# A change to a kernel

A Trainium2 kernel in Tile for eight cores. Each change is traced through the code before it is run; then its result is given, and at the end why.

## The inputs

From the reference program:

~~~python
kernel_name = 'mk_rec_standalone_d1_rec_9f20fc'
def setup_float32(seed: int = 0):
    np.random.seed(seed)
    _w = jnp.asarray
    def _rec_inputs():
        import jax
        import jax.numpy as jnp
        _rk = jax.random.key(0)
        r_sparse_embedding = -9.29491e-06 + 0.100016 * jax.random.normal(jax.random.fold_in(_rk, 1), (1024, 39, 64), jnp.float32)
        return r_sparse_embedding
    r_sparse_embedding = _rec_inputs()
    def _L0_rec_setup():
        import jax, jax.numpy as jnp
        import numpy as np
        B, F, E = (2048, 39, 64)
        HID = [64, 64, 64]
        def _cin_layer(Xk, X0, W, b):
            O = W.shape[0]
            Hk, Fdim = (Xk.shape[1], X0.shape[1])
            Wr = W.reshape(O, Hk, Fdim)
            return jnp.einsum('bhe,bfe,ohf->boe', Xk, X0, Wr) + b[None, :, None]
        key = jax.random.key(0)
        ks = jax.random.split(key, 10)
        x = jax.random.normal(ks[0], (B, F, E), dtype=jnp.float32) * 0.1
        in0, in12 = (F * F, F * HID[0])
        W0 = jax.random.normal(ks[1], (HID[0], in0), dtype=jnp.float32) * 0.02
        b0 = jnp.zeros((HID[0],), dtype=jnp.float32)
        W1 = jax.random.normal(ks[2], (HID[1], in12), dtype=jnp.float32) * 0.02
        b1 = jnp.zeros((HID[1],), dtype=jnp.float32)
        W2 = jax.random.normal(ks[3], (HID[2], in12), dtype=jnp.float32) * 0.02
        b2 = jnp.zeros((HID[2],), dtype=jnp.float32)
        fc_w = jax.random.normal(ks[4], (1, sum(HID)), dtype=jnp.float32) * 0.05
        fc_b = jnp.zeros((1,), dtype=jnp.float32)
        return {'sparse_embedding': x, 'W0': W0, 'b0': b0, 'W1': W1, 'b1': b1, 'W2': W2, 'b2': b2, 'fc_w': fc_w, 'fc_b': fc_b}
    _L0_rec_all = _L0_rec_setup()
    _L0_rec_in = {k: v for k, v in _L0_rec_all.items() if k in ('W0', 'b0', 'W1', 'b1', 'W2', 'b2', 'fc_w', 'fc_b', )}
    del _L0_rec_all
    return {
        "r_sparse_embedding": r_sparse_embedding,
        "L0_rec_W0": _L0_rec_in["W0"],
        "L0_rec_b0": _L0_rec_in["b0"],
        "L0_rec_W1": _L0_rec_in["W1"],
        "L0_rec_b1": _L0_rec_in["b1"],
        "L0_rec_W2": _L0_rec_in["W2"],
        "L0_rec_b2": _L0_rec_in["b2"],
        "L0_rec_fc_w": _L0_rec_in["fc_w"],
        "L0_rec_fc_b": _L0_rec_in["fc_b"],
    }
def setup_inputs():
    return {k: jnp.asarray(v).astype(jnp.bfloat16) for k, v in setup_float32(0).items()}
~~~

## The kernel

This version passes the check below.

~~~python
import concourse.bass as bass
from concourse import mybir
from concourse.masks import make_identity
BF = mybir.dt.bfloat16
F32 = mybir.dt.float32
MUL = mybir.AluOpType.mult
ADD = mybir.AluOpType.add
AF = mybir.ActivationFunctionType
AX = mybir.AxisListType
F, E, H = 39, 64, 64
NB = 128
N = NB * E
NC = 8
W = N // NC
HW = W // 2
SH = [(0, 0, 0), (22, 28, 34), (7, 16, 25), (3, 18, 33)]
PAIRS = [(0, 1), (0, 2), (0, 3), (1, 2), (1, 3), (2, 3)]
XR = 78
R3 = 3 * F
def input_shard_spec():
    return {"r_sparse_embedding": (("core_a", "core_b", "hbm"), None, None)}
def kernel(tc, ins, outs):
    nc = tc.nc
    x = ins["r_sparse_embedding"]
    W0, W1, W2 = ins["L0_rec_W0"], ins["L0_rec_W1"], ins["L0_rec_W2"]
    b0, b1, b2 = ins["L0_rec_b0"], ins["L0_rec_b1"], ins["L0_rec_b2"]
    fcw_d, fcb_d = ins["L0_rec_fc_w"], ins["L0_rec_fc_b"]
    out = outs[0]
    xv = x.rearrange("b f e -> f b e")
    xd = nc.dram_tensor("xd", [XR, N], BF)
    xdt = xd[:].tensor
    def xrows(first, step, stacks, c0, cols):
        return bass.AP(tensor=xdt, offset=first * N + c0, ap=[[step * N, stacks], [N, F], [1, cols]])
    with (
        tc.sbuf_pool(name="const", bufs=1) as cp,
        tc.sbuf_pool(name="res", bufs=1) as rp,
        tc.sbuf_pool(name="work", bufs=3) as wp,
        tc.psum_pool(name="ps", bufs=7) as pp,
        tc.psum_pool(name="pf", bufs=1) as pf,
    ):
        w0f = cp.tile([H, F * F], BF, name="w0f")
        nc.scalar.dma_start(out=w0f[:], in_=W0[:, :])
        w2f = cp.tile([H, H * F], BF, name="w2f")
        nc.scalar.dma_start(out=w2f[:], in_=W2[:, :])
        w1f = cp.tile([H, H * F], BF, name="w1f")
        nc.scalar.dma_start(out=w1f[:], in_=W1[:, :])
        fcw = cp.tile([H, 3], BF, name="fcw")
        nc.gpsimd.dma_start(out=fcw[:], in_=fcw_d[:, :].rearrange("a (l o) -> o (a l)", o=H), allow_slow_non_contiguous=True)
        bv = cp.tile([H, 3], BF, name="bv")
        for i, b in enumerate((b0, b1, b2)):
            nc.gpsimd.dma_start(out=bv[:, i : i + 1], in_=b[:].unsqueeze(1))
        fcb = cp.tile([1, 1], BF, name="fcb")
        nc.gpsimd.dma_start(out=fcb[:], in_=fcb_d[:].unsqueeze(1))
        ident = cp.tile([128, 128], BF, name="ident")
        make_identity(nc, ident[:])
        identf = cp.tile([128, 128], F32, name="identf")
        nc.vector.tensor_copy(identf[:], ident[:])
        sel = cp.tile([128, 2], BF, name="sel")
        nc.vector.memset(sel[:], 0.0)
        nc.vector.memset(sel[0:64, 0:1], 1.0)
        nc.vector.memset(sel[64:128, 1:2], 1.0)
        self_ = cp.tile([128, 2], F32, name="self_")
        nc.vector.tensor_copy(self_[:], sel[:])
        warm = cp.tile([1, 2], F32, name="warm")
        nc.scalar.activation(warm[0:1, 0:1], self_[0:1, 0:1], AF.Square)
        T, Y, V = [], [], []
        for c in range(NC):
            T.append(rp.tile([R3, 4, W], BF, name=f"T{c}"))
            Y.append(rp.tile([118, W], BF, name=f"Y{c}"))
            V.append(rp.tile([F, W], BF, name=f"V{c}"))
        for c in range(NC):
            nc.gpsimd.memset(Y[c][96:118, :], 1.0)
        nb = W // E
        for c in range(NC):
            c0 = c * W
            xc = xv[:, c * nb : (c + 1) * nb, :]
            t = T[c]
            if c == 0:
                nc.sync.dma_start(out=xd[0:F, c0 : c0 + W].rearrange("f (b e) -> f b e", e=E), in_=xc)
                nc.sync.dma_start(out=xd[F : 2 * F, c0 : c0 + W].rearrange("f (b e) -> f b e", e=E), in_=xc)
                nc.sync.dma_start(out=t[:, 0, :], in_=xrows(0, 0, 3, c0, W))
            else:
                nc.sync.dma_start(out=t[0:F, 0, :].rearrange("f (b e) -> f b e", e=E), in_=xc)
                src = t[0:F, 0, :]
                pitch = src.ap[0][0]
                nc.sync.dma_start(
                    out=bass.AP(tensor=xdt, offset=c0, ap=[[N, F], [F * N, 2], [1, W]]),
                    in_=bass.AP(tensor=src.tensor, offset=src.offset, ap=[[pitch, F], [0, 2], [1, W]]),
                )
                nc.sync.dma_start(out=t[F:R3, 0, :], in_=xrows(0, 0, 2, c0, W))
            for i in (1, 2, 3):
                s = SH[i]
                nc.sync.dma_start(out=t[:, i, :], in_=xrows(s[0], s[1] - s[0], 3, c0, W))
            nc.sync.dma_start(out=V[c][:], in_=xd[13 : 13 + F, c0 : c0 + W])
            nc.sync.dma_start(out=Y[c][39:64, :], in_=xd[0:25, c0 : c0 + W])
            nc.sync.dma_start(out=Y[c][103:117, :], in_=xd[25:39, c0 : c0 + W])
        xn = cp.tile([NB, F, E], BF, name="xn")
        nc.sync.dma_start(out=xn[:], in_=x[:, :, :])
        def pack(S, PW, L, lin, name):
            st = S[:].tensor
            pitch = S[:].ap[0][0]
            o0 = S[:].offset
            nc.vector.tensor_copy(S[:, 39:58, 0:39], S[:, 0:19, 0:39])
            D = cp.tile([H, 19, 77], BF, name="D" + name)
            nc.vector.tensor_tensor(
                D[:, :, 0:39],
                bass.AP(tensor=st, offset=o0 + 1, ap=[[pitch, H], [1, 19], [60, 39]]),
                bass.AP(tensor=st, offset=o0 + 59, ap=[[pitch, H], [59, 19], [60, 39]]),
                ADD,
            )
            nc.vector.tensor_copy(D[:, :, 39:77], D[:, :, 0:38])
            n = 0
            for t, (i, k) in enumerate(PAIRS):
                for j in range(3):
                    d = (SH[k][j] - SH[i][j]) % F
                    a = SH[i][j] % F
                    if d > 19:
                        d, a = F - d, SH[k][j] % F
                    dst, srcv = PW[:, t, F * j : F * j + F], D[:, d - 1, a : a + F]
                    if n % 3 == 0:
                        nc.scalar.copy(dst, srcv)
                    else:
                        nc.vector.tensor_copy(dst, srcv)
                    n += 1
            nc.vector.tensor_copy(PW[:, 6, 0:39], D[:, 12, 0:39])
            nc.vector.tensor_copy(
                PW[:, 6, 64:103], bass.AP(tensor=st, offset=o0, ap=[[pitch, H], [60, 39]])
            )
            if lin:
                nc.vector.tensor_copy(PW[:, 6, 39:64], S[:, 0:25, 58])
                nc.vector.tensor_copy(PW[:, 6, 103:117], S[:, 25:39, 58])
            ps = pp.tile([128, 7, H], BF, name="pw" + name, tag="a")
            for t in range(7):
                rows = 118 if t == 6 else R3
                nc.tensor.transpose(ps[0:rows, t, :], PW[:, t, 0:rows], ident[0:H, 0:H])
            nc.vector.tensor_copy(L[0:R3, 0:6, :], ps[0:R3, 0:6, :])
            nc.vector.tensor_copy(L[:, 6, :], ps[0:118, 6, :])
        PWq = cp.tile([H, 7, 128], BF, name="PWq")
        PWr = cp.tile([H, 7, 128], BF, name="PWr")
        nc.vector.memset(PWq[:], 0.0)
        nc.vector.memset(PWr[:], 0.0)
        Lq = cp.tile([118, 7, H], BF, name="Lq")
        Lr = cp.tile([118, 7, H], BF, name="Lr")
        Sq = cp.tile([H, 58, 59], BF, name="Sq")
        w0v = w0f[:].rearrange("o (f g) -> o f g", g=F)
        nc.vector.tensor_copy(Sq[:, 0:39, 0:39], w0v)
        nc.vector.tensor_copy(Sq[:, 0:39, 39:58], w0v[:, :, 0:19])
        nc.vector.tensor_copy(PWq[:, 6, 117:118], bv[:, 0:1])
        pack(Sq, PWq, Lq, False, "q")
        vt = pp.tile([F, H], F32, name="vt", tag="a")
        for h in range(H):
            nc.tensor.matmul(vt[:, h : h + 1], lhsT=w2f[:, F * h : F * h + F], rhs=fcw[:, 2:3], start=True, stop=True)
        vts = cp.tile([F, H], BF, name="vts")
        nc.vector.tensor_copy(vts[:], vt[:])
        vp = pp.tile([H, F], BF, name="vp", tag="a")
        nc.tensor.transpose(vp[:], vts[:], ident[0:F, 0:F])
        Vx = cp.tile([H, 59], BF, name="Vx")
        nc.vector.tensor_copy(Vx[:, 0:39], vp[:])
        nc.vector.tensor_copy(Vx[:, 39:58], vp[:, 0:19])
        nc.vector.tensor_copy(Vx[:, 58:59], fcw[:, 1:2])
        w1t = cp.tile([H, F, H], BF, name="w1t")
        w1v = w1f[:].rearrange("h (k f) -> h f k", f=F)
        nc.scalar.copy(w1t[:, 0:20, :], w1v[:, 0:20, :])
        nc.vector.tensor_copy(w1t[:, 20:39, :], w1v[:, 20:39, :])
        Sr = cp.tile([H, 58, 59], BF, name="Sr")
        for g in range(5):
            n = min(8, F - 8 * g)
            qp = pp.tile([H, 8, 59], F32, name=f"qp{g}", tag="a")
            for i in range(n):
                nc.tensor.matmul(qp[:, i, :], lhsT=w1t[:, 8 * g + i, :], rhs=Vx[:], start=True, stop=True)
            if g % 2:
                nc.scalar.copy(Sr[:, 8 * g : 8 * g + n, :], qp[:, 0:n, :])
            else:
                nc.vector.tensor_copy(Sr[:, 8 * g : 8 * g + n, :], qp[:, 0:n, :])
        nc.vector.tensor_copy(PWr[:, 6, 117:118], fcw[:, 0:1])
        pack(Sr, PWr, Lr, True, "r")
        b1r = cp.tile([H, 128], BF, name="b1r")
        nc.vector.tensor_copy(b1r[:], bv[:, 1:2].to_broadcast([H, 128]))
        cb = pp.tile([128, F], F32, name="cb", tag="a")
        nc.tensor.matmul(cb[:], lhsT=b1r[:], rhs=Vx[:, 0:39], start=True, stop=True)
        cbs = cp.tile([128, F], F32, name="cbs")
        nc.vector.tensor_copy(cbs[:], cb[:])
        kp = pp.tile([1, 1], F32, name="kp", tag="a")
        nc.tensor.matmul(kp[:], lhsT=bv[:, 1:2], rhs=fcw[:, 1:2], start=True, stop=False)
        nc.tensor.matmul(kp[:], lhsT=bv[:, 2:3], rhs=fcw[:, 2:3], start=False, stop=True)
        fcbf = cp.tile([1, 1], F32, name="fcbf")
        nc.vector.tensor_copy(fcbf[:], fcb[:])
        kst = cp.tile([1, 1], F32, name="kst")
        nc.vector.tensor_scalar(kst[:], kp[:], float(E), fcbf[0:1, 0:1], MUL, ADD)
        fin = pf.tile([128, 64], F32, name="fin")
        for c in range(NC):
            t = T[c]
            P = wp.tile([R3, 6, W], BF, name="P")
            for n, (i, k) in enumerate(PAIRS):
                nc.vector.tensor_tensor(P[:, n, :], t[:, i, :], t[:, k, :], MUL)
            nc.gpsimd.tensor_tensor(Y[c][0:F, :], t[0:F, 0, :], V[c][:], MUL)
            nc.scalar.activation(Y[c][64:103, :], t[0:F, 0, :], AF.Square)
            sb = []
            for nm, L in (("q", Lq), ("r", Lr)):
                ps = pp.tile([128, HW], F32, name="m" + nm, tag="a")
                for n in range(7):
                    for hf in range(2):
                        cs = slice(hf * HW, hf * HW + HW)
                        if n < 6:
                            lhsT, rhs = L[0:R3, n, :], P[:, n, cs]
                        else:
                            lhsT, rhs = L[:, 6, :], Y[c][:, cs]
                        nc.tensor.matmul(ps[64 * hf : 64 * hf + 64, :], lhsT=lhsT, rhs=rhs, start=n == 0, stop=n == 6)
                s = wp.tile([128, HW], BF, name="s" + nm)
                nc.scalar.copy(s[:], ps[:])
                sb.append(s)
            pr = wp.tile([128, HW], BF, name="pr")
            eng = nc.gpsimd if c < NC - 1 else nc.vector
            eng.tensor_tensor(pr[:], sb[0][:], sb[1][:], MUL)
            for k in range(HW // 128):
                nc.tensor.matmul(
                    fin[:, c * 8 + k : c * 8 + k + 5 : 4], lhsT=pr[:, 128 * k : 128 * k + 128], rhs=sel[:], start=True, stop=True
                )
        xs = cp.tile([NB, F], F32, name="xs")
        nc.vector.tensor_reduce(xs[:], xn[:], AX.X, ADD)
        nc.vector.tensor_tensor(xs[:], xs[:], cbs[:], MUL)
        yl = cp.tile([NB, 1], F32, name="yl")
        nc.vector.tensor_reduce(yl[:], xs[:], AX.X, ADD)
        fs = cp.tile([128, 64], F32, name="fs")
        nc.vector.tensor_copy(fs[:], fin[:])
        yp = pp.tile([1, NB], F32, name="yp", tag="a")
        nc.tensor.matmul(yp[:], lhsT=yl[:], rhs=identf[:], start=True, stop=False)
        nc.tensor.matmul(yp[:, 0:128:2], lhsT=self_[:, 0:1], rhs=fs[:], start=False, stop=False)
        nc.tensor.matmul(yp[:, 1:128:2], lhsT=self_[:, 1:2], rhs=fs[:], start=False, stop=True)
        mine = cp.tile([1, NB], BF, name="mine")
        nc.vector.tensor_scalar(mine[:], yp[:], kst[0:1, 0:1], None, ADD)
        every = cp.tile([1, 8, NB], BF, name="every")
        with tc.collective(replica_groups=[list(range(8))], shared_outs=[every[:]], sems=1) as cc:
            (recv,) = cc.sems
            cc.remote_dma_broadcast_einops(every[:], mine[:], remote_sem=recv, repeat="R p f -> S p R f")
            cc.wait_inc(recv, 16, acquire=[every[:]])
        nc.sync.dma_start(out=out[:, :].rearrange("(r b) o -> o r b", r=8), in_=every[:])
~~~

## The check

Each version is built for the chip and then run in the instruction-level simulator with its race detector on. The run must end, and the outputs must be finite and agree with the reference within bounds. A version can fail by a data race, a semaphore race, a deadlock, NaN or inf, wrong values, a read of memory that it has not written, or a refusal by the build. The simulator fills memory that was never written with NaN and refuses most reads of bytes that still belong to an earlier tile. Tile gives a tile its slot at its first write; tiles of one tag take their slots in the order in which the code first writes them, while other ready work may be reordered; a deadlock over slots is found when the kernel is built.

## Change 1, to the kernel above

~~~diff
--- before.py
+++ after.py
@@ -10,13 +10,27 @@
 F, E, H = 39, 64, 64
 NB = 128
 N = NB * E
-NC = 8
-W = N // NC
-HW = W // 2
+CH = [512, 512, 1024, 2048, 2048, 2048]
+C0 = [sum(CH[:i]) for i in range(len(CH))]
+SUB = [(c, o, min(1024, w)) for c, w in enumerate(CH) for o in range(0, w, 1024)]
+NS = len(SUB)
 SH = [(0, 0, 0), (22, 28, 34), (7, 16, 25), (3, 18, 33)]
-PAIRS = [(0, 1), (0, 2), (0, 3), (1, 2), (1, 3), (2, 3)]
+PAIRS = [(0, 1), (1, 2), (0, 2), (0, 3), (1, 3), (2, 3)]
+R3 = 3 * F
 XR = 78
-R3 = 3 * F
+def pack_runs(i, k):
+    pos = []
+    for j in range(3):
+        d, a = (SH[k][j] - SH[i][j]) % F, SH[i][j]
+        if d > 19:
+            d, a = F - d, SH[k][j]
+        pos.append((d, a))
+    (d0, a0), (d1, a1), (d2, a2) = pos
+    if d1 - d0 == d2 - d1 and a1 - a0 == a2 - a1:
+        return [(0, 3, d0, a0, d1 - d0, a1 - a0)]
+    if (d1 - d0) * 77 + a1 - a0 >= 0:
+        return [(0, 2, d0, a0, d1 - d0, a1 - a0), (2, 1, d2, a2, 0, 0)]
+    return [(0, 1, d0, a0, 0, 0), (1, 2, d1, a1, d2 - d1, a2 - a1)]
 def input_shard_spec():
     return {"r_sparse_embedding": (("core_a", "core_b", "hbm"), None, None)}
 def kernel(tc, ins, outs):
@@ -27,211 +41,302 @@
     fcw_d, fcb_d = ins["L0_rec_fc_w"], ins["L0_rec_fc_b"]
     out = outs[0]
     xv = x.rearrange("b f e -> f b e")
-    xd = nc.dram_tensor("xd", [XR, N], BF)
-    xdt = xd[:].tensor
-    def xrows(first, step, stacks, c0, cols):
-        return bass.AP(tensor=xdt, offset=first * N + c0, ap=[[step * N, stacks], [N, F], [1, cols]])
+    xds = [nc.dram_tensor(f"xd{c}", [XR, w], BF) for c, w in enumerate(CH)]
+    def xrows(c, dims, first):
+        w = CH[c]
+        return bass.AP(tensor=xds[c][:].tensor, offset=first * w, ap=[[s * w, n] for s, n in dims] + [[1, w]])
     with (
         tc.sbuf_pool(name="const", bufs=1) as cp,
         tc.sbuf_pool(name="res", bufs=1) as rp,
         tc.sbuf_pool(name="work", bufs=3) as wp,
         tc.psum_pool(name="ps", bufs=7) as pp,
         tc.psum_pool(name="pf", bufs=1) as pf,
+        tc.manual_schedule(),
     ):
-        w0f = cp.tile([H, F * F], BF, name="w0f")
-        nc.scalar.dma_start(out=w0f[:], in_=W0[:, :])
-        w2f = cp.tile([H, H * F], BF, name="w2f")
-        nc.scalar.dma_start(out=w2f[:], in_=W2[:, :])
-        w1f = cp.tile([H, H * F], BF, name="w1f")
-        nc.scalar.dma_start(out=w1f[:], in_=W1[:, :])
-        fcw = cp.tile([H, 3], BF, name="fcw")
-        nc.gpsimd.dma_start(out=fcw[:], in_=fcw_d[:, :].rearrange("a (l o) -> o (a l)", o=H), allow_slow_non_contiguous=True)
-        bv = cp.tile([H, 3], BF, name="bv")
-        for i, b in enumerate((b0, b1, b2)):
-            nc.gpsimd.dma_start(out=bv[:, i : i + 1], in_=b[:].unsqueeze(1))
-        fcb = cp.tile([1, 1], BF, name="fcb")
-        nc.gpsimd.dma_start(out=fcb[:], in_=fcb_d[:].unsqueeze(1))
-        ident = cp.tile([128, 128], BF, name="ident")
-        make_identity(nc, ident[:])
-        identf = cp.tile([128, 128], F32, name="identf")
-        nc.vector.tensor_copy(identf[:], ident[:])
-        sel = cp.tile([128, 2], BF, name="sel")
-        nc.vector.memset(sel[:], 0.0)
-        nc.vector.memset(sel[0:64, 0:1], 1.0)
-        nc.vector.memset(sel[64:128, 1:2], 1.0)
-        self_ = cp.tile([128, 2], F32, name="self_")
-        nc.vector.tensor_copy(self_[:], sel[:])
-        warm = cp.tile([1, 2], F32, name="warm")
-        nc.scalar.activation(warm[0:1, 0:1], self_[0:1, 0:1], AF.Square)
-        T, Y, V = [], [], []
-        for c in range(NC):
-            T.append(rp.tile([R3, 4, W], BF, name=f"T{c}"))
-            Y.append(rp.tile([118, W], BF, name=f"Y{c}"))
-            V.append(rp.tile([F, W], BF, name=f"V{c}"))
-        for c in range(NC):
-            nc.gpsimd.memset(Y[c][96:118, :], 1.0)
-        nb = W // E
-        for c in range(NC):
-            c0 = c * W
-            xc = xv[:, c * nb : (c + 1) * nb, :]
-            t = T[c]
-            if c == 0:
-                nc.sync.dma_start(out=xd[0:F, c0 : c0 + W].rearrange("f (b e) -> f b e", e=E), in_=xc)
-                nc.sync.dma_start(out=xd[F : 2 * F, c0 : c0 + W].rearrange("f (b e) -> f b e", e=E), in_=xc)
-                nc.sync.dma_start(out=t[:, 0, :], in_=xrows(0, 0, 3, c0, W))
+        V, G, A, SP = nc.vector, nc.gpsimd, nc.scalar, nc.sync
+        T = [rp.tile([128, 4, w], BF, name=f"T{c}") for c, w in enumerate(CH)]
+        Y = [rp.tile([103, 2, w], BF, name=f"Y{c}") for c, w in enumerate(CH)]
+        def x_xd(c):
+            for r in (0, F):
+                SP.dma_start(
+                    out=xds[c][r : r + F, :].rearrange("f (b e) -> f b e", e=E),
+                    in_=xv[:, C0[c] // E : (C0[c] + CH[c]) // E, :],
+                )
+        def x_T(c):
+            SP.dma_start(
+                out=T[c][0:F, 0, :].rearrange("f (b e) -> f b e", e=E),
+                in_=xv[:, C0[c] // E : (C0[c] + CH[c]) // E, :],
+            )
+        def T_xd(c):
+            src = T[c][0:F, 0, :]
+            w = CH[c]
+            SP.dma_start(
+                out=bass.AP(tensor=xds[c][:].tensor, offset=0, ap=[[w, F], [F * w, 2], [1, w]]),
+                in_=bass.AP(tensor=src.tensor, offset=src.offset, ap=[[src.ap[0][0], F], [0, 2], [1, w]]),
+            )
+        def xd_T(c, first):
+            if first:
+                SP.dma_start(out=T[c][0:R3, 0, :], in_=xrows(c, [(0, 3), (1, F)], 0))
             else:
-                nc.sync.dma_start(out=t[0:F, 0, :].rearrange("f (b e) -> f b e", e=E), in_=xc)
-                src = t[0:F, 0, :]
-                pitch = src.ap[0][0]
-                nc.sync.dma_start(
-                    out=bass.AP(tensor=xdt, offset=c0, ap=[[N, F], [F * N, 2], [1, W]]),
-                    in_=bass.AP(tensor=src.tensor, offset=src.offset, ap=[[pitch, F], [0, 2], [1, W]]),
-                )
-                nc.sync.dma_start(out=t[F:R3, 0, :], in_=xrows(0, 0, 2, c0, W))
+                SP.dma_start(out=T[c][F:R3, 0, :], in_=xrows(c, [(0, 2), (1, F)], 0))
             for i in (1, 2, 3):
                 s = SH[i]
-                nc.sync.dma_start(out=t[:, i, :], in_=xrows(s[0], s[1] - s[0], 3, c0, W))
-            nc.sync.dma_start(out=V[c][:], in_=xd[13 : 13 + F, c0 : c0 + W])
-            nc.sync.dma_start(out=Y[c][39:64, :], in_=xd[0:25, c0 : c0 + W])
-            nc.sync.dma_start(out=Y[c][103:117, :], in_=xd[25:39, c0 : c0 + W])
+                if i == 2:
+                    SP.dma_start(out=T[c][R3:128, 0:3, :], in_=xrows(c, [(1, 11), (13, 3)], 0))
+                SP.dma_start(out=T[c][0:R3, i, :], in_=xrows(c, [(s[1] - s[0], 3), (1, F)], s[0]))
+            SP.dma_start(out=Y[c][0:6, 0, :], in_=xrows(c, [(13, 3), (1, 2)], 11))
+            SP.dma_start(out=Y[c][0:6, 1, :], in_=xrows(c, [(13, 3), (1, 2)], 24))
+        w0f = cp.tile([H, F * F], BF, name="w0f")
+        w2f = cp.tile([H, H * F], BF, name="w2f")
+        w1f = cp.tile([H, H * F], BF, name="w1f")
+        fcw = cp.tile([H, 3], BF, name="fcw")
+        bv = cp.tile([H, 3], BF, name="bv")
+        fcb = cp.tile([1, 1], BF, name="fcb")
         xn = cp.tile([NB, F, E], BF, name="xn")
-        nc.sync.dma_start(out=xn[:], in_=x[:, :, :])
-        def pack(S, PW, L, lin, name):
-            st = S[:].tensor
-            pitch = S[:].ap[0][0]
-            o0 = S[:].offset
-            nc.vector.tensor_copy(S[:, 39:58, 0:39], S[:, 0:19, 0:39])
-            D = cp.tile([H, 19, 77], BF, name="D" + name)
-            nc.vector.tensor_tensor(
+        x_xd(0)
+        SP.dma_start(out=w0f[:], in_=W0[:, :])
+        SP.dma_start(out=w2f[:], in_=W2[:, :])
+        G.dma_start(out=fcw[:], in_=fcw_d[:, :].rearrange("a (l o) -> o (a l)", o=H), allow_slow_non_contiguous=True)
+        G.dma_start(out=bv[:, 0:1], in_=b0[:].unsqueeze(1))
+        x_T(1)
+        warm = cp.tile([1, 2], F32, name="warm")
+        V.memset(warm[:], 1.0)
+        A.activation(warm[0:1, 0:1], warm[0:1, 1:2], AF.Square)
+        ident = cp.tile([128, 128], BF, name="ident")
+        G.memset(T[0][96:128, 3, :], 1.0)
+        make_identity(nc, ident[:])
+        PWq = cp.tile([H, 7, 128], BF, name="PWq")
+        PWr = cp.tile([H, 7, 128], BF, name="PWr")
+        V.memset(PWq[:], 0.0)
+        V.memset(PWr[:, 6, :], 0.0)
+        sel = cp.tile([128, 2], BF, name="sel")
+        V.memset(sel[:], 0.0)
+        V.memset(sel[0:64, 0:1], 1.0)
+        V.memset(sel[64:128, 1:2], 1.0)
+        self_ = cp.tile([128, 2], F32, name="self_")
+        V.tensor_copy(self_[:], sel[:])
+        V.memset(Y[0][0:64, 0, :], 1.0)
+        G.memset(T[1][96:128, 3, :], 1.0)
+        G.memset(Y[1][0:64, 0, :], 1.0)
+        G.memset(T[2][96:128, 3, :], 1.0)
+        xd_T(0, True)
+        T_xd(1)
+        SP.dma_start(out=w1f[:], in_=W1[:, :])
+        x_T(2)
+        def make_D(S, D, eng):
+            st, pitch, o0 = S[:].tensor, S[:].ap[0][0], S[:].offset
+            eng.tensor_copy(S[:, 39:58, 0:39], S[:, 0:19, 0:39])
+            eng.tensor_tensor(
                 D[:, :, 0:39],
                 bass.AP(tensor=st, offset=o0 + 1, ap=[[pitch, H], [1, 19], [60, 39]]),
                 bass.AP(tensor=st, offset=o0 + 59, ap=[[pitch, H], [59, 19], [60, 39]]),
                 ADD,
             )
-            nc.vector.tensor_copy(D[:, :, 39:77], D[:, :, 0:38])
-            n = 0
+            eng.tensor_copy(D[:, :, 39:77], D[:, :, 0:38])
+        def pack(S, D, PW, lin, engs):
+            st, pitch, o0 = S[:].tensor, S[:].ap[0][0], S[:].offset
+            dt, dp, d0 = D[:].tensor, D[:].ap[0][0], D[:].offset
+            cps = []
             for t, (i, k) in enumerate(PAIRS):
-                for j in range(3):
-                    d = (SH[k][j] - SH[i][j]) % F
-                    a = SH[i][j] % F
-                    if d > 19:
-                        d, a = F - d, SH[k][j] % F
-                    dst, srcv = PW[:, t, F * j : F * j + F], D[:, d - 1, a : a + F]
-                    if n % 3 == 0:
-                        nc.scalar.copy(dst, srcv)
-                    else:
-                        nc.vector.tensor_copy(dst, srcv)
-                    n += 1
-            nc.vector.tensor_copy(PW[:, 6, 0:39], D[:, 12, 0:39])
-            nc.vector.tensor_copy(
-                PW[:, 6, 64:103], bass.AP(tensor=st, offset=o0, ap=[[pitch, H], [60, 39]])
+                for j, n, d, a, sd, sa in pack_runs(i, k):
+                    cps.append(
+                        (
+                            PW[:, t, F * j : F * (j + n)].rearrange("h (j f) -> h j f", f=F),
+                            bass.AP(
+                                tensor=dt, offset=d0 + (d - 1) * 77 + a, ap=[[dp, H], [sd * 77 + sa, n], [1, F]]
+                            ),
+                        )
+                    )
+            c13 = d0 + 12 * 77
+            cps.append((PW[:, 0:3, R3:128], bass.AP(tensor=dt, offset=c13, ap=[[dp, H], [13, 3], [1, 11]])))
+            cps.append(
+                (
+                    PW[:, 6, 32:38].rearrange("h (i f) -> h i f", f=2),
+                    bass.AP(tensor=dt, offset=c13 + 11, ap=[[dp, H], [13, 3], [1, 2]]),
+                )
             )
+            cps.append((PW[:, 6, 64:103], bass.AP(tensor=st, offset=o0, ap=[[pitch, H], [60, 39]])))
             if lin:
-                nc.vector.tensor_copy(PW[:, 6, 39:64], S[:, 0:25, 58])
-                nc.vector.tensor_copy(PW[:, 6, 103:117], S[:, 25:39, 58])
+                ln = o0 + 58
+                cps.append((PW[:, 3:6, R3:128], bass.AP(tensor=st, offset=ln, ap=[[pitch, H], [13 * 59, 3], [59, 11]])))
+                cps.append(
+                    (
+                        PW[:, 6, 0:6].rearrange("h (i f) -> h i f", f=2),
+                        bass.AP(tensor=st, offset=ln + 11 * 59, ap=[[pitch, H], [13 * 59, 3], [59, 2]]),
+                    )
+                )
+            for n, (o, i) in enumerate(cps):
+                e = engs[n % len(engs)]
+                (e.copy if e is A else e.tensor_copy)(o, i)
+        def transpose_w(PW, L, name, cpy):
             ps = pp.tile([128, 7, H], BF, name="pw" + name, tag="a")
             for t in range(7):
-                rows = 118 if t == 6 else R3
-                nc.tensor.transpose(ps[0:rows, t, :], PW[:, t, 0:rows], ident[0:H, 0:H])
-            nc.vector.tensor_copy(L[0:R3, 0:6, :], ps[0:R3, 0:6, :])
-            nc.vector.tensor_copy(L[:, 6, :], ps[0:118, 6, :])
-        PWq = cp.tile([H, 7, 128], BF, name="PWq")
-        PWr = cp.tile([H, 7, 128], BF, name="PWr")
-        nc.vector.memset(PWq[:], 0.0)
-        nc.vector.memset(PWr[:], 0.0)
-        Lq = cp.tile([118, 7, H], BF, name="Lq")
-        Lr = cp.tile([118, 7, H], BF, name="Lr")
+                nc.tensor.transpose(ps[:, t, :], PW[:, t, :], ident[0:H, 0:H])
+            cpy(L[:], ps[:])
+        Lq = cp.tile([128, 7, H], BF, name="Lq")
+        Lr = cp.tile([128, 7, H], BF, name="Lr")
+        Dq = cp.tile([H, 19, 77], BF, name="Dq")
+        Dr = cp.tile([H, 19, 77], BF, name="Dr")
         Sq = cp.tile([H, 58, 59], BF, name="Sq")
+        Sr = cp.tile([H, 58, 59], BF, name="Sr")
         w0v = w0f[:].rearrange("o (f g) -> o f g", g=F)
-        nc.vector.tensor_copy(Sq[:, 0:39, 0:39], w0v)
-        nc.vector.tensor_copy(Sq[:, 0:39, 39:58], w0v[:, :, 0:19])
-        nc.vector.tensor_copy(PWq[:, 6, 117:118], bv[:, 0:1])
-        pack(Sq, PWq, Lq, False, "q")
+        A.copy(Sq[:, 0:39, 39:58], w0v[:, :, 0:19])
+        V.tensor_copy(Sq[:, 0:39, 0:39], w0v)
+        V.tensor_copy(PWq[:, 6, 38:39], bv[:, 0:1])
+        make_D(Sq, Dq, V)
+        pack(Sq, Dq, PWq, False, [V, V, A])
         vt = pp.tile([F, H], F32, name="vt", tag="a")
         for h in range(H):
             nc.tensor.matmul(vt[:, h : h + 1], lhsT=w2f[:, F * h : F * h + F], rhs=fcw[:, 2:3], start=True, stop=True)
         vts = cp.tile([F, H], BF, name="vts")
-        nc.vector.tensor_copy(vts[:], vt[:])
+        transpose_w(PWq, Lq, "q", A.copy)
+        A.copy(vts[:], vt[:])
         vp = pp.tile([H, F], BF, name="vp", tag="a")
         nc.tensor.transpose(vp[:], vts[:], ident[0:F, 0:F])
         Vx = cp.tile([H, 59], BF, name="Vx")
-        nc.vector.tensor_copy(Vx[:, 0:39], vp[:])
-        nc.vector.tensor_copy(Vx[:, 39:58], vp[:, 0:19])
-        nc.vector.tensor_copy(Vx[:, 58:59], fcw[:, 1:2])
+        A.copy(Vx[:, 0:39], vp[:])
+        A.copy(Vx[:, 39:58], vp[:, 0:19])
+        G.tensor_copy(Vx[:, 58:59], fcw[:, 1:2])
         w1t = cp.tile([H, F, H], BF, name="w1t")
         w1v = w1f[:].rearrange("h (k f) -> h f k", f=F)
-        nc.scalar.copy(w1t[:, 0:20, :], w1v[:, 0:20, :])
-        nc.vector.tensor_copy(w1t[:, 20:39, :], w1v[:, 20:39, :])
-        Sr = cp.tile([H, 58, 59], BF, name="Sr")
+        P, ps, sb = {}, {}, {}
+        fin = pf.tile([128, 64], F32, name="fin")
+        def vec(s):
+            c, o, w = SUB[s]
+            t = T[c]
+            P[s] = wp.tile([128, 6, 1024], BF, name="P")
+            for n, (i, k) in enumerate(PAIRS):
+                V.tensor_tensor(P[s][:, n, 0:w], t[:, i, o : o + w], t[:, k, o : o + w], MUL)
+        def pairs(s):
+            c, o, w = SUB[s]
+            cs = slice(o, o + w)
+            G.tensor_tensor(Y[c][32:38, 0, cs], Y[c][0:6, 0, cs], Y[c][0:6, 1, cs], MUL)
+        def squares(s):
+            c, o, w = SUB[s]
+            A.activation(Y[c][64:103, 0, o : o + w], T[c][0:F, 0, o : o + w], AF.Square)
+        def mm(s, nm):
+            c, o, w = SUB[s]
+            hw = w // 2
+            L = Lq if nm == "q" else Lr
+            p = pp.tile([128, 512], F32, name="m" + nm, tag="a")
+            ps[nm, s] = p
+            for n in range(7):
+                for hf in range(2):
+                    if n < 6:
+                        lhsT, rhs = L[:, n, :], P[s][:, n, hf * hw : hf * hw + hw]
+                    else:
+                        lhsT, rhs = L[0:103, 6, :], Y[c][:, 0, o + hf * hw : o + hf * hw + hw]
+                    nc.tensor.matmul(p[64 * hf : 64 * hf + 64, 0:hw], lhsT=lhsT, rhs=rhs, start=n == 0, stop=n == 6)
+        def evac(s, nm):
+            hw = SUB[s][2] // 2
+            sb[nm, s] = wp.tile([128, 512], BF, name="s" + nm)
+            A.copy(sb[nm, s][:, 0:hw], ps[nm, s][:, 0:hw])
+        def prod(s, eng):
+            hw = SUB[s][2] // 2
+            sb["p", s] = wp.tile([128, 512], BF, name="pr")
+            eng.tensor_tensor(sb["p", s][:, 0:hw], sb["q", s][:, 0:hw], sb["r", s][:, 0:hw], MUL)
+        def finish(s):
+            c, o, w = SUB[s]
+            hw = w // 2
+            for k in range(hw // 128):
+                b = (C0[c] + o) // 128 + k
+                nc.tensor.matmul(
+                    fin[:, b : b + hw // 128 + 1 : hw // 128],
+                    lhsT=sb["p", s][:, 128 * k : 128 * k + 128], rhs=sel[:], start=True, stop=True,
+                )
+        xd_T(1, False)
+        T_xd(2)
+        x_T(3)
+        squares(0)
+        vec(0)
+        pairs(0)
+        squares(1)
+        mm(0, "q")
+        evac(0, "q")
+        A.copy(w1t[:, 0:20, :], w1v[:, 0:20, :])
+        G.tensor_copy(w1t[:, 20:39, :], w1v[:, 20:39, :])
+        pairs(1)
+        vec(1)
         for g in range(5):
             n = min(8, F - 8 * g)
             qp = pp.tile([H, 8, 59], F32, name=f"qp{g}", tag="a")
             for i in range(n):
                 nc.tensor.matmul(qp[:, i, :], lhsT=w1t[:, 8 * g + i, :], rhs=Vx[:], start=True, stop=True)
-            if g % 2:
-                nc.scalar.copy(Sr[:, 8 * g : 8 * g + n, :], qp[:, 0:n, :])
-            else:
-                nc.vector.tensor_copy(Sr[:, 8 * g : 8 * g + n, :], qp[:, 0:n, :])
-        nc.vector.tensor_copy(PWr[:, 6, 117:118], fcw[:, 0:1])
-        pack(Sr, PWr, Lr, True, "r")
+            A.copy(Sr[:, 8 * g : 8 * g + n, :], qp[:, 0:n, :])
+        G.tensor_copy(PWr[:, 6, 38:39], fcw[:, 0:1])
+        mm(1, "q")
+        evac(1, "q")
+        make_D(Sr, Dr, G)
+        G.memset(Y[2][0:64, 0, :], 1.0)
+        pack(Sr, Dr, PWr, True, [A])
+        transpose_w(PWr, Lr, "r", A.copy)
+        xd_T(2, False)
+        T_xd(3)
+        x_T(4)
+        vec(2)
+        pairs(2)
+        squares(2)
+        G.dma_start(out=bv[:, 1:2], in_=b1[:].unsqueeze(1))
+        G.dma_start(out=bv[:, 2:3], in_=b2[:].unsqueeze(1))
+        G.dma_start(out=fcb[:], in_=fcb_d[:].unsqueeze(1))
+        mm(0, "r")
+        evac(0, "r")
+        for c in (3, 4, 5):
+            for o in (0, 1024):
+                G.memset(T[c][96:128, 3, o : o + 1024], 1.0)
+                G.memset(Y[c][0:64, 0, o : o + 1024], 1.0)
+            xd_T(c, False)
+            if c < 5:
+                T_xd(c + 1)
+            if c < 4:
+                x_T(c + 2)
+        SP.dma_start(out=xn[:], in_=x[:, :, :])
+        for s in range(1, NS):
+            if s + 2 < NS:
+                pairs(s + 2)
+                squares(s + 2)
+            if s + 2 < NS:
+                vec(s + 2)
+            if s + 1 < NS:
+                mm(s + 1, "q")
+                evac(s + 1, "q")
+            prod(s - 1, G)
+            mm(s, "r")
+            evac(s, "r")
+            finish(s - 1)
+        prod(NS - 1, V)
+        identf = cp.tile([128, 128], F32, name="identf")
+        G.tensor_copy(identf[:], ident[:])
         b1r = cp.tile([H, 128], BF, name="b1r")
-        nc.vector.tensor_copy(b1r[:], bv[:, 1:2].to_broadcast([H, 128]))
+        G.tensor_copy(b1r[:], bv[:, 1:2].to_broadcast([H, 128]))
         cb = pp.tile([128, F], F32, name="cb", tag="a")
         nc.tensor.matmul(cb[:], lhsT=b1r[:], rhs=Vx[:, 0:39], start=True, stop=True)
         cbs = cp.tile([128, F], F32, name="cbs")
-        nc.vector.tensor_copy(cbs[:], cb[:])
+        A.copy(cbs[:], cb[:])
         kp = pp.tile([1, 1], F32, name="kp", tag="a")
         nc.tensor.matmul(kp[:], lhsT=bv[:, 1:2], rhs=fcw[:, 1:2], start=True, stop=False)
         nc.tensor.matmul(kp[:], lhsT=bv[:, 2:3], rhs=fcw[:, 2:3], start=False, stop=True)
         fcbf = cp.tile([1, 1], F32, name="fcbf")
-        nc.vector.tensor_copy(fcbf[:], fcb[:])
+        G.tensor_copy(fcbf[:], fcb[:])
         kst = cp.tile([1, 1], F32, name="kst")
-        nc.vector.tensor_scalar(kst[:], kp[:], float(E), fcbf[0:1, 0:1], MUL, ADD)
-        fin = pf.tile([128, 64], F32, name="fin")
-        for c in range(NC):
-            t = T[c]
-            P = wp.tile([R3, 6, W], BF, name="P")
-            for n, (i, k) in enumerate(PAIRS):
-                nc.vector.tensor_tensor(P[:, n, :], t[:, i, :], t[:, k, :], MUL)
-            nc.gpsimd.tensor_tensor(Y[c][0:F, :], t[0:F, 0, :], V[c][:], MUL)
-            nc.scalar.activation(Y[c][64:103, :], t[0:F, 0, :], AF.Square)
-            sb = []
-            for nm, L in (("q", Lq), ("r", Lr)):
-                ps = pp.tile([128, HW], F32, name="m" + nm, tag="a")
-                for n in range(7):
-                    for hf in range(2):
-                        cs = slice(hf * HW, hf * HW + HW)
-                        if n < 6:
-                            lhsT, rhs = L[0:R3, n, :], P[:, n, cs]
-                        else:
-                            lhsT, rhs = L[:, 6, :], Y[c][:, cs]
-                        nc.tensor.matmul(ps[64 * hf : 64 * hf + 64, :], lhsT=lhsT, rhs=rhs, start=n == 0, stop=n == 6)
-                s = wp.tile([128, HW], BF, name="s" + nm)
-                nc.scalar.copy(s[:], ps[:])
-                sb.append(s)
-            pr = wp.tile([128, HW], BF, name="pr")
-            eng = nc.gpsimd if c < NC - 1 else nc.vector
-            eng.tensor_tensor(pr[:], sb[0][:], sb[1][:], MUL)
-            for k in range(HW // 128):
-                nc.tensor.matmul(
-                    fin[:, c * 8 + k : c * 8 + k + 5 : 4], lhsT=pr[:, 128 * k : 128 * k + 128], rhs=sel[:], start=True, stop=True
-                )
+        V.tensor_scalar(kst[:], kp[:], float(E), fcbf[0:1, 0:1], MUL, ADD)
         xs = cp.tile([NB, F], F32, name="xs")
-        nc.vector.tensor_reduce(xs[:], xn[:], AX.X, ADD)
-        nc.vector.tensor_tensor(xs[:], xs[:], cbs[:], MUL)
+        V.tensor_reduce(xs[:], xn[:], AX.X, ADD)
+        V.tensor_tensor(xs[:], xs[:], cbs[:], MUL)
         yl = cp.tile([NB, 1], F32, name="yl")
-        nc.vector.tensor_reduce(yl[:], xs[:], AX.X, ADD)
+        V.tensor_reduce(yl[:], xs[:], AX.X, ADD)
+        finish(NS - 1)
         fs = cp.tile([128, 64], F32, name="fs")
-        nc.vector.tensor_copy(fs[:], fin[:])
+        V.tensor_copy(fs[:], fin[:])
         yp = pp.tile([1, NB], F32, name="yp", tag="a")
         nc.tensor.matmul(yp[:], lhsT=yl[:], rhs=identf[:], start=True, stop=False)
         nc.tensor.matmul(yp[:, 0:128:2], lhsT=self_[:, 0:1], rhs=fs[:], start=False, stop=False)
         nc.tensor.matmul(yp[:, 1:128:2], lhsT=self_[:, 1:2], rhs=fs[:], start=False, stop=True)
         mine = cp.tile([1, NB], BF, name="mine")
-        nc.vector.tensor_scalar(mine[:], yp[:], kst[0:1, 0:1], None, ADD)
+        V.tensor_scalar(mine[:], yp[:], kst[0:1, 0:1], None, ADD)
         every = cp.tile([1, 8, NB], BF, name="every")
         with tc.collective(replica_groups=[list(range(8))], shared_outs=[every[:]], sems=1) as cc:
             (recv,) = cc.sems
             cc.remote_dma_broadcast_einops(every[:], mine[:], remote_sem=recv, repeat="R p f -> S p R f")
             cc.wait_inc(recv, 16, acquire=[every[:]])
-        nc.sync.dma_start(out=out[:, :].rearrange("(r b) o -> o r b", r=8), in_=every[:])
+        SP.dma_start(out=out[:, :].rearrange("(r b) o -> o r b", r=8), in_=every[:])
~~~

### Trace

1. Hunks in order.
 - Constants: `NC`, `W`, `HW` go. `CH`, `C0`, `SUB`, `NS` arrive, `PAIRS` is reordered, and `pack_runs` is new.
 - DRAM scratch: one `xd{c}` of [78, w] per chunk. `tc.manual_schedule()` is entered.
 - Tiles: `T` becomes [128, 4, w], `Y` becomes [103, 2, w], and the old `V` tiles go.
 - Loads become `x_xd`, `x_T`, `T_xd`, `xd_T`, all on the sync queue.
 - Weight packing is split into `make_D`, `pack`, `transpose_w`.
 - The chunk loop becomes `vec`, `pairs`, `squares`, `mm`, `evac`, `prod`, `finish`, pipelined by hand.
 - The tail moves copies to GpSimd and ScalarE; the collective is kept.

2. Chunk indices. `CH` sums to 8192, and `C0` is 0, 512, 1024, 2048, 4096, 6144, all multiples of 64. `SUB` has three single entries and three pairs, so `NS` = 9. In `finish`, w=512 gives hw=256 and slice `b : b+3 : 2`, two columns. w=1024 gives `b : b+5 : 4`, also two. Column b + hf*hw/128 is the 128-block index of that half, so `fin` columns 0..63 are each written once. The last trip has b from 56 and reaches 63.

3. Do the distance runs still cover the same pairs? (0,1) gives (d,a) = (17,22),(11,28),(5,34), one uniform run. (1,2) gives (15,7),(12,16),(9,25), uniform. (0,2) gives (7,0),(16,0),(14,25), split 2+1. (0,3) gives (3,0),(18,0),(6,33), split 2+1. (1,3) gives (19,3),(10,18),(1,33), uniform. (2,3) gives (4,3),(2,16),(8,25), split 1+2. These are the 18 distances other than 13, and a+38 stays below 77.

4. The uniform runs have negative middle steps: -6*77+6 = -456, then -222 and -678. Is that out of range or illegal? For (0,1) the start is 16*77+22 and the last run starts at 4*77+34, inside D's 1463-element row. The partition step is dim 0 alone. The Trainium skill's SBUF page records correct VectorE reads with a later step going backwards along the partition, so that operand form is supported there. For ScalarE it does not say. The steps fit 16 signed bits. How the dependency tracker bounds such a pattern is not printed; this remains a residual risk.

5. Distance 13 has 39 terms. Rows 117..127 of `T` slots 0..2 hold x[p], x[p+13], x[p+26] from `[(1, 11), (13, 3)]`. Pairs 0, 1, 2 are (0,1), (1,2), (0,2), so the products match D[12] at a = p, 13+p, 26+p; the third wraps because 26+13 = 39. `PW[:, 0:3, R3:128]` takes exactly those. The other six use `Y[0:6, 0]` = rows 11,12,24,25,37,38 and `Y[0:6, 1]` = rows 24,25,37,38,50,51, the last two being 11 and 12 again. Weights sit in `PW[:, 6, 32:38]`, matching the output at `Y[32:38]`.

6. Linear terms: slot 3 rows 117..127 are 1.0, so pairs 3, 4, 5 yield x[p], x[p+13], x[p+26], against `PW[:, 3:6, R3:128]`. The remaining six are `PW[:, 6, 0:6]` against `Y[0:6, 0]`. The constant sits at column 38, where `Y` keeps 1.0. The sum is complete at 33+6.

7. Are any NaN bytes multiplied? `Y` slot 0 rows 0..63 are memset for every chunk, and rows 64..102 come from `squares`. `L[0:103, 6, :]` stops there. `PWq` is zeroed entirely. `PWr` is zeroed only in tile 6, but tiles 0..5 get columns 0..116 from the runs and 117..127 from the two tail copies, since `lin` is True. `Sr` receives all 59 columns for rows 0..38, and `make_D` fills rows 39..57, columns 0..38. The largest reads are S[a, a+19] at column 57 and S[57, 38]. The reads are covered.

8. Program order of writes before reads. Memsets of `T[c][96:128, 3]` precede the `xd_T(c)` that overwrites rows 96..116: chunks 0..2 early, 3..5 inside their loop. `Y[2]` is memset just after `make_D(Sr...)`, ahead of `xd_T(2, False)`. The load chain is x_T(1), T_xd(1), x_T(2), xd_T(1), T_xd(2), x_T(3), xd_T(2), T_xd(3), x_T(4), xd_T(3), T_xd(4), x_T(5), xd_T(4), T_xd(5), xd_T(5). Every scratch read follows its write in the trace. Sync-queue order does not order a DMA's read after an earlier DMA's write, so the tracked dependency on `xd{c}` must supply the waits; the code gives the tracker real tensors. `bv[:, 1:3]` and `fcb` load before the tail.

9. Slot deadlock under a fixed order? `P` has 3 slots: `vec(3)` in trip s=1 needs P[0] free, and `mm(0, "r")` stands before the loop. In trip s, `vec(s+2)` needs P[s-1], whose last reader `mm(s-1, "r")` is in trip s-1; the last is vec(8) in trip 6. `sq`: `evac(3,"q")` in trip 2 needs `prod(0)`, in trip 1. `pr`: `prod` and `finish` share a trip. PSUM tag "a" runs vt, pwq, vp, mq0, qp0 to qp4, mq1, pwr, mr0, then alternating mq/mr up to mr7, then mr8, cb, kp, yp. Each is evacuated before the seventh successor is written, vt by `A.copy(vts...)` well before qp3. Written order itself is a completing schedule.

10. Pipeline coverage. `pairs`, `squares`, `vec` run 0..2 ahead and 3..8 in trips 1..6. q runs 0,1 then 2..8; r runs 0 then 1..8; `prod` and `finish` run 0..7, with 8 at the end.

11. Operand legality. GpSimd touches only SBUF: `cb` and `vt` are evacuated by `A.copy`, and `kp` by VectorE. `pairs` reads partition 0 and writes partition 32 on GpSimd. The Trainium skill's GPSIMD page says each core works on its native 16 partitions, and gives no rule for a shifted output; the start is quadrant-aligned, but this is the least supported operand. VectorE's paired inputs share a start partition. PSUM: pw is 896 B, qp 1888 B, m 2048 B; 7+1 banks.

12. DMA shapes: `Y[0:6]` as [6, w] from [3, 2, w] has equal element order. The highest scratch row is 34+38 = 72 of 78.

13. SBUF bytes per partition: T 65536, Y 32768, P 36864, s/pr 9216, constants about 52 KB, in all near 196.5 KB against about 213 KB. It fits with more than 15 KB spare.

14. Weighing: no certain fault was met. The riskiest accesses are the negative-step copies and the quadrant-shifted GpSimd product. The first is closed as to range by `(0, 3, d0, a0, d1 - d0, a1 - a0)` staying inside D; the second is aligned at `Y[c][32:38, 0, cs]`. The forecast is a pass, with a build refusal or missed dependency as what remains.

Verdict before the run: it passes the check (chance of passing: 77 in 100).

### Result

The version passed the check.

## Why change 1 passed

A near version read memory that it had not written, or went out of bounds:

~~~text
concourse.bass_interp.WorkerFailure: Worker process crashed during simulation: 1 (exit code 1), 2 (exit code 1), 3 (exit code 1), 4 (exit code 1), 5 (exit code 1), 6 (exit code 1), 7 (exit code 1), 8 (exit code 1)
Worker 1 raised RuntimeError: Attempt to read data for sbuf tensor T1_112 (id: 7) accessed memory that's partially uninitialized
(The other workers' errors are in this exception's `raised`, and on stderr.)
~~~

From that version to this one:

~~~diff
--- before.py
+++ after.py
@@ -245,4 +245,7 @@
                     lhsT=sb["p", s][:, 128 * k : 128 * k + 128], rhs=sel[:], start=True, stop=True,
                 )
+        xd_T(1, False)
+        T_xd(2)
+        x_T(3)
         squares(0)
         vec(0)
@@ -255,7 +258,4 @@
         pairs(1)
         vec(1)
-        xd_T(1, False)
-        T_xd(2)
-        x_T(3)
         for g in range(5):
             n = min(8, F - 8 * g)
@@ -271,10 +271,10 @@
         pack(Sr, Dr, PWr, True, [A])
         transpose_w(PWr, Lr, "r", A.copy)
+        xd_T(2, False)
+        T_xd(3)
+        x_T(4)
         vec(2)
         pairs(2)
         squares(2)
-        xd_T(2, False)
-        T_xd(3)
-        x_T(4)
         G.dma_start(out=bv[:, 1:2], in_=b1[:].unsqueeze(1))
         G.dma_start(out=bv[:, 2:3], in_=b2[:].unsqueeze(1))
~~~

Every product tile reads all 128 partitions of four slots. `vec(1)` multiplies `t[:, i, o : o + w]` by `t[:, k, o : o + w]`, so all of `T[1]` must be filled first. Before `xd_T(1, False)`, only `x_T(1)` (rows 0..38 of slot 0) and the memset of `T[1][96:128, 3, :]` have written it.

In the near version `vec(1)` stood in front of `xd_T(1, False)`. Nothing had then been written to rows 39..127 of slot 0 or to slots 1 and 2. A dependency tracker can only make a read wait for a write that the code has already issued; a later load is ordered after the read. The run stopped on `T1_112`, "partially uninitialized". The message names the tensor but not the instruction; it is likely the first product in `vec(1)`, since `squares(1)` reads only the rows `x_T(1)` wrote. `pairs(1)` also preceded the load of `Y[1][0:6, 1]`; the run does not name it.

Here `xd_T(1, False)` stands before `squares(0)`, and `xd_T(2, False)` before `vec(2)`, which had the same inversion. Chunks 3 to 5 are loaded before the loop that calls `vec(s + 2)`. The deciding rule is the code's write-before-read order plus the check's refusal of unwritten bytes.

On a chip. No chip run of this version is shown, and a pass in the simulator leaves that open.

The trace in hindsight. The forecast was right. Steps 7 and 8 came nearest: they found the memsets and the scratch writes ahead of their readers. Neither set `xd_T(1, False)` against `vec(1)`, or `xd_T(2, False)` against `vec(2)`, which is the order the near version broke; step 8's load chain lists the calls without their compute readers. The recount of distances, steps, slots, PSUM tiles and bytes agrees. The run settles, for the build and the simulator only, the negative-step copies of step 4, the tracking of the scratch tensors in step 8 and the GpSimd product shifted to partition 32 in step 11.

To carry over. When loads and compute are reordered by hand under a manual schedule, set each whole-tile read beside every DMA and memset that fills its rows and slots, and check that all of them are issued earlier in the code.
